# CIN tower kernel: new schedule of full and split tiles, deeper z and split rings, and the x staging buffer moved into `last`

A Trainium2 kernel in raw Bass, reviewed for correctness before it was run.

## The reference

~~~python
import numpy as np
import jax
import jax.numpy as jnp
def _softmax(x, axis=-1):
    return jax.nn.softmax(x, axis=axis)
def _gelu(x):
    return jax.nn.gelu(x, approximate=True)
def _silu(x):
    return jax.nn.silu(x)
def _sigmoid(x):
    return jax.nn.sigmoid(x)
def _layernorm(x, axis=-1, eps=1e-05):
    m = jnp.mean(x, axis=axis, keepdims=True)
    v = jnp.var(x, axis=axis, keepdims=True)
    return (x - m) / jnp.sqrt(v + eps)
def _scatter_add(tgt, idx, src, axis=0):
    return tgt.at[idx].add(src)
def _segment_sum(src, seg, n):
    return jax.ops.segment_sum(src, seg, n)
kernel_name = 'mk_dlrm_tower_d1_rec_r8_4abdee'
def setup_inputs(seed: int=0):
    np.random.seed(seed)
    _w = jnp.asarray
    def _rec_inputs():
        import jax
        import jax.numpy as jnp
        _tk = jax.random.key(seed)
        dense_ctx = jax.random.normal(jax.random.fold_in(_tk, 190), (1024, 16), jnp.float32)
        ids = jnp.stack([jax.random.randint(jax.random.fold_in(_tk, 200 + f), (1024,), 0, v, jnp.int32) for f, v in enumerate([125000, 1000, 1250, 12500, 1000, 12500, 125000, 1000, 125000, 125000, 12500, 12500, 1000, 125000, 1250, 1250, 12500, 125000, 125000, 1250, 1000, 12500, 125000, 1250, 12500, 125000, 12500, 1000, 1000, 125000, 1250, 12500, 125000, 1250, 1250, 12500, 1250, 1250, 125000])], axis=1)
        tbl_0 = 0.05 * jax.random.normal(jax.random.fold_in(_tk, 500 + 0), (125000, 16), jnp.float32)
        tbl_1 = 0.05 * jax.random.normal(jax.random.fold_in(_tk, 500 + 1), (1000, 16), jnp.float32)
        tbl_2 = 0.05 * jax.random.normal(jax.random.fold_in(_tk, 500 + 2), (1250, 16), jnp.float32)
        tbl_3 = 0.05 * jax.random.normal(jax.random.fold_in(_tk, 500 + 3), (12500, 16), jnp.float32)
        tbl_4 = 0.05 * jax.random.normal(jax.random.fold_in(_tk, 500 + 4), (1000, 16), jnp.float32)
        tbl_5 = 0.05 * jax.random.normal(jax.random.fold_in(_tk, 500 + 5), (12500, 16), jnp.float32)
        tbl_6 = 0.05 * jax.random.normal(jax.random.fold_in(_tk, 500 + 6), (125000, 16), jnp.float32)
        tbl_7 = 0.05 * jax.random.normal(jax.random.fold_in(_tk, 500 + 7), (1000, 16), jnp.float32)
        tbl_8 = 0.05 * jax.random.normal(jax.random.fold_in(_tk, 500 + 8), (125000, 16), jnp.float32)
        tbl_9 = 0.05 * jax.random.normal(jax.random.fold_in(_tk, 500 + 9), (125000, 16), jnp.float32)
        tbl_10 = 0.05 * jax.random.normal(jax.random.fold_in(_tk, 500 + 10), (12500, 16), jnp.float32)
        tbl_11 = 0.05 * jax.random.normal(jax.random.fold_in(_tk, 500 + 11), (12500, 16), jnp.float32)
        tbl_12 = 0.05 * jax.random.normal(jax.random.fold_in(_tk, 500 + 12), (1000, 16), jnp.float32)
        tbl_13 = 0.05 * jax.random.normal(jax.random.fold_in(_tk, 500 + 13), (125000, 16), jnp.float32)
        tbl_14 = 0.05 * jax.random.normal(jax.random.fold_in(_tk, 500 + 14), (1250, 16), jnp.float32)
        tbl_15 = 0.05 * jax.random.normal(jax.random.fold_in(_tk, 500 + 15), (1250, 16), jnp.float32)
        tbl_16 = 0.05 * jax.random.normal(jax.random.fold_in(_tk, 500 + 16), (12500, 16), jnp.float32)
        tbl_17 = 0.05 * jax.random.normal(jax.random.fold_in(_tk, 500 + 17), (125000, 16), jnp.float32)
        tbl_18 = 0.05 * jax.random.normal(jax.random.fold_in(_tk, 500 + 18), (125000, 16), jnp.float32)
        tbl_19 = 0.05 * jax.random.normal(jax.random.fold_in(_tk, 500 + 19), (1250, 16), jnp.float32)
        tbl_20 = 0.05 * jax.random.normal(jax.random.fold_in(_tk, 500 + 20), (1000, 16), jnp.float32)
        tbl_21 = 0.05 * jax.random.normal(jax.random.fold_in(_tk, 500 + 21), (12500, 16), jnp.float32)
        tbl_22 = 0.05 * jax.random.normal(jax.random.fold_in(_tk, 500 + 22), (125000, 16), jnp.float32)
        tbl_23 = 0.05 * jax.random.normal(jax.random.fold_in(_tk, 500 + 23), (1250, 16), jnp.float32)
        tbl_24 = 0.05 * jax.random.normal(jax.random.fold_in(_tk, 500 + 24), (12500, 16), jnp.float32)
        tbl_25 = 0.05 * jax.random.normal(jax.random.fold_in(_tk, 500 + 25), (125000, 16), jnp.float32)
        tbl_26 = 0.05 * jax.random.normal(jax.random.fold_in(_tk, 500 + 26), (12500, 16), jnp.float32)
        tbl_27 = 0.05 * jax.random.normal(jax.random.fold_in(_tk, 500 + 27), (1000, 16), jnp.float32)
        tbl_28 = 0.05 * jax.random.normal(jax.random.fold_in(_tk, 500 + 28), (1000, 16), jnp.float32)
        tbl_29 = 0.05 * jax.random.normal(jax.random.fold_in(_tk, 500 + 29), (125000, 16), jnp.float32)
        tbl_30 = 0.05 * jax.random.normal(jax.random.fold_in(_tk, 500 + 30), (1250, 16), jnp.float32)
        tbl_31 = 0.05 * jax.random.normal(jax.random.fold_in(_tk, 500 + 31), (12500, 16), jnp.float32)
        tbl_32 = 0.05 * jax.random.normal(jax.random.fold_in(_tk, 500 + 32), (125000, 16), jnp.float32)
        tbl_33 = 0.05 * jax.random.normal(jax.random.fold_in(_tk, 500 + 33), (1250, 16), jnp.float32)
        tbl_34 = 0.05 * jax.random.normal(jax.random.fold_in(_tk, 500 + 34), (1250, 16), jnp.float32)
        tbl_35 = 0.05 * jax.random.normal(jax.random.fold_in(_tk, 500 + 35), (12500, 16), jnp.float32)
        tbl_36 = 0.05 * jax.random.normal(jax.random.fold_in(_tk, 500 + 36), (1250, 16), jnp.float32)
        tbl_37 = 0.05 * jax.random.normal(jax.random.fold_in(_tk, 500 + 37), (1250, 16), jnp.float32)
        tbl_38 = 0.05 * jax.random.normal(jax.random.fold_in(_tk, 500 + 38), (125000, 16), jnp.float32)
        _rk = jax.random.fold_in(_tk, 7)
        W_top1 = 0.0606339 * jax.random.normal(jax.random.fold_in(_tk, 801), (272, 512), jnp.float32)
        W_top2 = 0.0441942 * jax.random.normal(jax.random.fold_in(_tk, 802), (512, 256), jnp.float32)
        W_top3 = 0.0625 * jax.random.normal(jax.random.fold_in(_tk, 803), (256, 1), jnp.float32)
        b_top1 = jnp.zeros((512,), jnp.float32)
        b_top2 = jnp.zeros((256,), jnp.float32)
        return (dense_ctx, ids, tbl_0, tbl_1, tbl_2, tbl_3, tbl_4, tbl_5, tbl_6, tbl_7, tbl_8, tbl_9, tbl_10, tbl_11, tbl_12, tbl_13, tbl_14, tbl_15, tbl_16, tbl_17, tbl_18, tbl_19, tbl_20, tbl_21, tbl_22, tbl_23, tbl_24, tbl_25, tbl_26, tbl_27, tbl_28, tbl_29, tbl_30, tbl_31, tbl_32, tbl_33, tbl_34, tbl_35, tbl_36, tbl_37, tbl_38, W_top1, b_top1, W_top2, b_top2, W_top3)
    dense_ctx, ids, tbl_0, tbl_1, tbl_2, tbl_3, tbl_4, tbl_5, tbl_6, tbl_7, tbl_8, tbl_9, tbl_10, tbl_11, tbl_12, tbl_13, tbl_14, tbl_15, tbl_16, tbl_17, tbl_18, tbl_19, tbl_20, tbl_21, tbl_22, tbl_23, tbl_24, tbl_25, tbl_26, tbl_27, tbl_28, tbl_29, tbl_30, tbl_31, tbl_32, tbl_33, tbl_34, tbl_35, tbl_36, tbl_37, tbl_38, W_top1, b_top1, W_top2, b_top2, W_top3 = _rec_inputs()
    def _L0_rec_setup():
        import jax, jax.numpy as jnp
        import numpy as np
        B, F, D = (1024, 39, 16)
        HIDDEN = [128, 128, 128]
        def _cin(x, Ws, bs):
            F0 = x.shape[1]
            h = x
            outs = []
            n = len(Ws)
            for i, (W, b) in enumerate(zip(Ws, bs)):
                L = W.shape[-1]
                Fk = h.shape[1]
                Wr = W.reshape(F0, Fk, L)
                z = jnp.einsum('bfd,bgd->bfgd', x, h)
                cur = jax.nn.relu(jnp.einsum('bfgd,fgl->bld', z, Wr) + b[None, :, None])
                if i != n - 1:
                    h = cur[:, :L // 2]
                    direct = cur[:, L // 2:]
                else:
                    direct = cur
                outs.append(direct)
            return jnp.concatenate(outs, axis=1).sum(-1)
        key = jax.random.key(seed)
        ks = jax.random.split(key, 8)
        x = jax.random.normal(ks[0], (B, F, D), dtype=jnp.float32)
        field_nums = [F]
        Ws, bs = ([], [])
        for i, L in enumerate(HIDDEN):
            fan_in = field_nums[0] * field_nums[-1]
            lim = np.sqrt(6.0 / fan_in)
            Ws.append(jax.random.uniform(ks[1 + i], (fan_in, L), jnp.float32, -lim, lim))
            bs.append(jnp.zeros((L,), jnp.float32))
            field_nums.append(L // 2)
        return {'x': x, 'W0': Ws[0], 'W1': Ws[1], 'W2': Ws[2], 'b0': bs[0], 'b1': bs[1], 'b2': bs[2]}
    _L0_rec_all = _L0_rec_setup()
    _L0_rec_in = {k: v for k, v in _L0_rec_all.items() if k in ('W0', 'W1', 'W2', 'b0', 'b1', 'b2')}
    del _L0_rec_all
    return {'dense_ctx': dense_ctx, 'ids': ids, 'tbl_0': tbl_0, 'tbl_1': tbl_1, 'tbl_2': tbl_2, 'tbl_3': tbl_3, 'tbl_4': tbl_4, 'tbl_5': tbl_5, 'tbl_6': tbl_6, 'tbl_7': tbl_7, 'tbl_8': tbl_8, 'tbl_9': tbl_9, 'tbl_10': tbl_10, 'tbl_11': tbl_11, 'tbl_12': tbl_12, 'tbl_13': tbl_13, 'tbl_14': tbl_14, 'tbl_15': tbl_15, 'tbl_16': tbl_16, 'tbl_17': tbl_17, 'tbl_18': tbl_18, 'tbl_19': tbl_19, 'tbl_20': tbl_20, 'tbl_21': tbl_21, 'tbl_22': tbl_22, 'tbl_23': tbl_23, 'tbl_24': tbl_24, 'tbl_25': tbl_25, 'tbl_26': tbl_26, 'tbl_27': tbl_27, 'tbl_28': tbl_28, 'tbl_29': tbl_29, 'tbl_30': tbl_30, 'tbl_31': tbl_31, 'tbl_32': tbl_32, 'tbl_33': tbl_33, 'tbl_34': tbl_34, 'tbl_35': tbl_35, 'tbl_36': tbl_36, 'tbl_37': tbl_37, 'tbl_38': tbl_38, 'W_top1': W_top1, 'b_top1': b_top1, 'W_top2': W_top2, 'b_top2': b_top2, 'W_top3': W_top3, 'L0_rec_W0': _L0_rec_in['W0'], 'L0_rec_W1': _L0_rec_in['W1'], 'L0_rec_W2': _L0_rec_in['W2'], 'L0_rec_b0': _L0_rec_in['b0'], 'L0_rec_b1': _L0_rec_in['b1'], 'L0_rec_b2': _L0_rec_in['b2']}
def reference(dense_ctx, ids, tbl_0, tbl_1, tbl_2, tbl_3, tbl_4, tbl_5, tbl_6, tbl_7, tbl_8, tbl_9, tbl_10, tbl_11, tbl_12, tbl_13, tbl_14, tbl_15, tbl_16, tbl_17, tbl_18, tbl_19, tbl_20, tbl_21, tbl_22, tbl_23, tbl_24, tbl_25, tbl_26, tbl_27, tbl_28, tbl_29, tbl_30, tbl_31, tbl_32, tbl_33, tbl_34, tbl_35, tbl_36, tbl_37, tbl_38, W_top1, b_top1, W_top2, b_top2, W_top3, L0_rec_W0, L0_rec_W1, L0_rec_W2, L0_rec_b0, L0_rec_b1, L0_rec_b2):
    import jax
    import jax.numpy as jnp
    def _L0_rec_ref(x, W0, W1, W2, b0, b1, b2):
        import jax, jax.numpy as jnp
        import numpy as np
        B, F, D = (1024, 39, 16)
        HIDDEN = [128, 128, 128]
        def _cin(x, Ws, bs):
            F0 = x.shape[1]
            h = x
            outs = []
            n = len(Ws)
            for i, (W, b) in enumerate(zip(Ws, bs)):
                L = W.shape[-1]
                Fk = h.shape[1]
                Wr = W.reshape(F0, Fk, L)
                z = jnp.einsum('bfd,bgd->bfgd', x, h)
                cur = jax.nn.relu(jnp.einsum('bfgd,fgl->bld', z, Wr) + b[None, :, None])
                if i != n - 1:
                    h = cur[:, :L // 2]
                    direct = cur[:, L // 2:]
                else:
                    direct = cur
                outs.append(direct)
            return jnp.concatenate(outs, axis=1).sum(-1)
        return _cin(x, [W0, W1, W2], [b0, b1, b2])
    e = jnp.stack([tbl_0[ids[:, 0]], tbl_1[ids[:, 1]], tbl_2[ids[:, 2]], tbl_3[ids[:, 3]], tbl_4[ids[:, 4]], tbl_5[ids[:, 5]], tbl_6[ids[:, 6]], tbl_7[ids[:, 7]], tbl_8[ids[:, 8]], tbl_9[ids[:, 9]], tbl_10[ids[:, 10]], tbl_11[ids[:, 11]], tbl_12[ids[:, 12]], tbl_13[ids[:, 13]], tbl_14[ids[:, 14]], tbl_15[ids[:, 15]], tbl_16[ids[:, 16]], tbl_17[ids[:, 17]], tbl_18[ids[:, 18]], tbl_19[ids[:, 19]], tbl_20[ids[:, 20]], tbl_21[ids[:, 21]], tbl_22[ids[:, 22]], tbl_23[ids[:, 23]], tbl_24[ids[:, 24]], tbl_25[ids[:, 25]], tbl_26[ids[:, 26]], tbl_27[ids[:, 27]], tbl_28[ids[:, 28]], tbl_29[ids[:, 29]], tbl_30[ids[:, 30]], tbl_31[ids[:, 31]], tbl_32[ids[:, 32]], tbl_33[ids[:, 33]], tbl_34[ids[:, 34]], tbl_35[ids[:, 35]], tbl_36[ids[:, 36]], tbl_37[ids[:, 37]], tbl_38[ids[:, 38]]], axis=1)
    z = _L0_rec_ref(e, L0_rec_W0, L0_rec_W1, L0_rec_W2, L0_rec_b0, L0_rec_b1, L0_rec_b2)
    z = z.reshape(z.shape[0], -1)
    h = jnp.concatenate([z, dense_ctx], axis=1)
    h = jnp.maximum(h @ W_top1 + b_top1, 0.0)
    h = jnp.maximum(h @ W_top2 + b_top2, 0.0)
    y = h @ W_top3
    return y
_drawn_inputs = setup_inputs
def setup_inputs(seed=0):
    import zlib
    import numpy as np
    out = dict(_drawn_inputs(seed))
    spreads = {'b_top1': (0.0, 2.0),
     'b_top2': (0.0, 2.0),
     'L0_rec_b0': (0.0, 0.333),
     'L0_rec_b1': (0.0, 0.48),
     'L0_rec_b2': (0.0, 0.8)}
    factors = {'tbl_0': 8.0,
     'tbl_1': 8.0,
     'tbl_2': 8.0,
     'tbl_3': 8.0,
     'tbl_4': 8.0,
     'tbl_5': 8.0,
     'tbl_6': 8.0,
     'tbl_7': 8.0,
     'tbl_8': 8.0,
     'tbl_9': 8.0,
     'tbl_10': 8.0,
     'tbl_11': 8.0,
     'tbl_12': 8.0,
     'tbl_13': 8.0,
     'tbl_14': 8.0,
     'tbl_15': 8.0,
     'tbl_16': 8.0,
     'tbl_17': 8.0,
     'tbl_18': 8.0,
     'tbl_19': 8.0,
     'tbl_20': 8.0,
     'tbl_21': 8.0,
     'tbl_22': 8.0,
     'tbl_23': 8.0,
     'tbl_24': 8.0,
     'tbl_25': 8.0,
     'tbl_26': 8.0,
     'tbl_27': 8.0,
     'tbl_28': 8.0,
     'tbl_29': 8.0,
     'tbl_30': 8.0,
     'tbl_31': 8.0,
     'tbl_32': 8.0,
     'tbl_33': 8.0,
     'tbl_34': 8.0,
     'tbl_35': 8.0,
     'tbl_36': 8.0,
     'tbl_37': 8.0,
     'tbl_38': 8.0,
     'L0_rec_W0': 8.0,
     'L0_rec_W1': 5.651,
     'L0_rec_W2': 4.837,
     'dense_ctx': 8.0}
    for name, (base, spread) in spreads.items():
        noise = np.random.default_rng([zlib.crc32(name.encode()), seed]).standard_normal(out[name].shape)
        drawn = base * np.exp(spread * noise) if base else spread * noise
        out[name] = jnp.asarray(drawn.astype(out[name].dtype))
    for name, factor in factors.items():
        out[name] = (out[name] * factor).astype(out[name].dtype)
    return out
~~~

## The kernel before

This version passed the check below.

~~~python
from contextlib import ExitStack
import concourse.bass as bass
from concourse import mybir
F32 = mybir.dt.float32
I32 = mybir.dt.int32
U32 = mybir.dt.uint32
ALU = mybir.AluOpType
ACT = mybir.ActivationFunctionType
AX = mybir.AxisListType
P = 128
B, F, D, L = 1024, 39, 16, 128
H = L // 2
NB = B // P
HD = D // 2
N = HD * P
BK = 512
NBK = N // BK
NST = 2 * NB
K = 3
SH = (F + 1) // 2
T0 = -(-SH // K)
R0 = K * F
XR = F + T0 * K - 1
T1 = -(-F // 2)
DN = 16
M1, M2 = 512, 256
F32R = mybir.dt.float32r
KINDS0 = "FDFFDFF"
KINDS1 = "".join("G" if t % 2 == 0 else "D" if t % 6 == 3 else "F" for t in range(T1))
KINDS = {0: KINDS0, 1: KINDS1, 2: KINDS1}
ROUND = T0 + 2 * T1
PAIR = 2 * ROUND
HEAD = T0 + T1
ROUND_KINDS = KINDS[0] + KINDS[2] + KINDS[1]
HEAD_KINDS = KINDS[0] + KINDS[1]
PAIR_KINDS = ROUND_KINDS + ROUND_KINDS
LAST_KINDS = ROUND_KINDS + KINDS[2]
RING = 4
SPLIT_RING = 3
XS_RING = 3
LAG_SUB = 2
LAG_READ = 3
def kind(kinds, i):
    return kinds[i] if i >= 0 else HEAD_KINDS[i + HEAD]
def splits(kinds, i, which="DG"):
    if i >= 0:
        return sum(k in which for k in kinds[:i + 1])
    return -sum(k in which for k in HEAD_KINDS[i + 1 + HEAD:])
def total(which, j):
    return sum(k in which for k in HEAD_KINDS) + j * sum(k in which for k in PAIR_KINDS)
def slot(i):
    return i % RING if i >= 0 else (PAIR + i) % RING
def split_slot(kinds, i):
    n = splits(kinds, i) - 1
    return n % SPLIT_RING if n >= 0 else (splits(PAIR_KINDS, PAIR - 1) + n) % SPLIT_RING
def before(i):
    m = i - 1
    while slot(m) != slot(i):
        m -= 1
    return m
def split_before(kinds, i):
    m = i - 1
    while m >= -HEAD and (kind(kinds, m) == "F" or split_slot(kinds, m) != split_slot(kinds, i)):
        m -= 1
    return m if m >= -HEAD else None
def start(j):
    return HEAD + PAIR * j
def rows1(t):
    return P if 2 * t + 1 < F else H
def which_tile(kinds, i):
    if i < 0:
        i += HEAD
        return (0, i) if i < T0 else (1, i - T0)
    if kinds is LAST_KINDS and i >= ROUND:
        return 2, i - ROUND
    i %= ROUND
    return (0, i) if i < T0 else (2, i - T0) if i < T0 + T1 else (1, i - T0 - T1)
def cin_tower(nc, dense, ids, tables, w_top1, b_top1, w_top2, b_top2, w_top3, w0, w1, w2, b0, b1, b2, out):
    xT = nc.dram_tensor("xT", [NB, 2, XR, N], F32, kind="Internal").ap()
    w0_cols = nc.dram_tensor("w0_cols", [F, XR, L], F32, kind="Internal").ap()
    w0_rows = nc.dram_tensor("w0_rows", [XR, F, L], F32, kind="Internal").ap()
    with ExitStack() as ctx:
        def sb(name, shape, dt=F32):
            return ctx.enter_context(nc.sbuf_tensor(name, shape, dt))
        def sem(name):
            return ctx.enter_context(nc.semaphore(name))
        curA, curB, h1, h2 = [ctx.enter_context(nc.psum_tensor(n, [P, N], F32)) for n in ("curA", "curB", "h1", "h2")]
        ident = sb("ident", [P, P])
        idx = sb("idx", [P, F], I32)
        emb = sb("emb", [P, F * D])
        dn = sb("dn", [P, NB, DN])
        xc = sb("xc", [F, N])
        xk = sb("xk", [R0, N])
        xs = sb("xs", [R0, XS_RING, N])
        xr = sb("xr", [P, T1, N])
        z = sb("z", [P, RING, N])
        zh = sb("zh", [P, SPLIT_RING, N], F32R)
        zl = sb("zl", [P, SPLIT_RING, N], F32R)
        direct = sb("direct", [P, N])
        last = sb("last", [P, N])
        zA = sb("zA", [P, B])
        zB = sb("zB", [P, B])
        sumA = sb("sumA", [P, P])
        sumB = sb("sumB", [P, P])
        bias0 = sb("bias0", [P, 1])
        bias1 = sb("bias1", [P, 1])
        bias2 = sb("bias2", [P, 1])
        bt1 = sb("bt1", [P, M1 // P])
        bt2 = sb("bt2", [P, M2 // P])
        wt3 = sb("wt3", [P, M2 // P])
        wf = {n: sb(f"wf{n}", [P, KINDS[n].count("F"), L]) for n in KINDS}
        wh = {n: sb(f"wh{n}", [P, len(KINDS[n]) - KINDS[n].count("F"), L], F32R) for n in KINDS}
        wl = {n: sb(f"wl{n}", [P, len(KINDS[n]) - KINDS[n].count("F"), L], F32R) for n in KINDS}
        def full_at(n, t):
            return KINDS[n][:t].count("F")
        def split_at(n, t):
            return t - full_at(n, t)
        per = N // L
        stage = {0: xr[:, 0:1, :].rearrange("p a (t l) -> p (a t) l", l=L)[:, 0:T0, :],
                 1: xr[:, 2:2 + -(-T1 // per), :].rearrange("p a (t l) -> p (a t) l", l=L)[:, 0:T1, :],
                 2: xr[:, 5:5 + -(-T1 // per), :].rearrange("p a (t l) -> p (a t) l", l=L)[:, 0:T1, :]}
        w0t = xr[:, 1:2, :].rearrange("p a (t l) -> p (a t) l", l=L)[:, 0:T0, :]
        emb1 = zB[:, 0:F * D]
        hid1 = xr[:, 0:M1 // P, :]
        hid2 = xr[:, 4:4 + M2 // P, :]
        y = xr[0:1, 6, :]
        wA = xr[:, 7, 0:M1]
        wB = xr[:, 7, M1:2 * M1]
        wC = xr[0:DN, 8, 0:M1]
        wt2 = xr[:, 9, :].rearrange("p (k n) -> p k n", n=M2)
        zC = xr[0:DN, 10, :]
        TOP_SLOTS = 11
        ident_zeroed = sem("ident_zeroed")
        ident_ready = sem("ident_ready")
        idx_loaded = sem("idx_loaded")
        gathered = sem("gathered")
        emb_copied = sem("emb_copied")
        small_loaded = sem("small_loaded")
        weights_loaded = sem("weights_loaded")
        w0_copied = sem("w0_copied")
        w0_zeroed = sem("w0_zeroed")
        w0_loaded = sem("w0_loaded")
        w0_summed = sem("w0_summed")
        w_hi = sem("w_hi")
        w_lo = sem("w_lo")
        transposed = sem("transposed")
        xc_copied = sem("xc_copied")
        xT_written = [sem(f"xT_written{h}") for h in range(2)]
        xk_loaded = sem("xk_loaded")
        xs_loaded = [sem(f"xs_loaded{r}") for r in range(XS_RING)]
        xr_loaded = [sem(f"xr_loaded{q}") for q in range(T1 // 2)]
        z_ready = sem("z_ready")
        hi_ready = sem("hi_ready")
        lo_dve = sem("lo_dve")
        lo_pool = sem("lo_pool")
        z_used = sem("z_used")
        read0 = sem("read0")
        read1 = sem("read1")
        read2 = sem("read2")
        sum_done = sem("sum_done")
        add_done = sem("add_done")
        top_loaded = sem("top_loaded")
        dense_turned = sem("dense_turned")
        dense_copied = sem("dense_copied")
        top_done = sem("top_done")
        top_read = sem("top_read")
        out_written = sem("out_written")
        block = ctx.enter_context(nc.Block())
        @block.gpsimd
        def _(pool):
            def load_ids(b):
                pool.dma_start(idx[:, :], ids[bass.ds(b * P, P), :]).then_inc(idx_loaded, 16)
            def gather(f, to):
                nc.gpsimd.indirect_dma_start(
                    out=to[:, f * D:(f + 1) * D], out_offset=None, in_=tables[f],
                    in_offset=bass.IndirectOffsetOnAxis(ap=idx[:, f:f + 1].bitcast(U32), axis=0),
                ).then_inc(gathered, 16)
            def subtract(kinds, j, i):
                if kind(kinds, i) == "G":
                    r = rows1(which_tile(kinds, i)[1])
                    q = split_slot(kinds, i)
                    pool.wait_ge(hi_ready, total("DG", j) + splits(kinds, i))
                    nc.gpsimd.tensor_tensor(zl[0:r, q, :], z[0:r, slot(i), :], zh[0:r, q, :],
                                            ALU.subtract).then_inc(lo_pool, 1)
            load_ids(0)
            nc.gpsimd.memset(ident[:], 1.0).then_inc(ident_zeroed, 1)
            pool.wait_ge(idx_loaded, 16)
            for f in range(F):
                gather(f, emb)
            pool.wait_ge(ident_zeroed, 1)
            nc.gpsimd.affine_select(out=ident[:], in_=ident[:], compare_op=ALU.is_equal, fill=0.0, base=0,
                                    pattern=[[-1, P]], channel_multiplier=1).then_inc(ident_ready, 1)
            pool.wait_ge(gathered, 16 * F)
            load_ids(1)
            pool.wait_ge(idx_loaded, 32)
            f = 0
            while f < F - T1:
                gather(f, emb1)
                f += 1
            for i in range(-HEAD, 0):
                if i >= -T1:
                    gather(f, emb1)
                    f += 1
                subtract(PAIR_KINDS, 0, i)
            def turn(kinds, j, gathers):
                f = 0
                first, step = 22, (PAIR - 26) / F
                for i in range(len(kinds)):
                    subtract(kinds, j, i)
                    if gathers and i == first:
                        pool.wait_ge(gathered, 16 * F * (j + 2))
                        pool.wait_ge(transposed, 4 * (j + 2))
                        load_ids(j + 2)
                    if gathers and i == first + 1:
                        pool.wait_ge(idx_loaded, 16 * (j + 3))
                        pool.nop(nofuse=True)
                    while gathers and f < F and i >= first + 1 + f * step:
                        gather(f, emb)
                        f += 1
                assert not gathers or f == F
            with pool.Fori(0, NB - 2) as j:
                turn(PAIR_KINDS, j, True)
            turn(PAIR_KINDS, NB - 2, False)
            turn(LAST_KINDS, NB - 1, False)
        @block.sync
        def _(sp):
            w0v = w0.rearrange("(f g) l -> f g l", f=F)
            sp.dma_start(w0_cols[:, 0:F, :], w0v).then_inc(w0_copied, 16)
            sp.dma_start(w0_cols[:, F:XR, :], w0v[:, 0:XR - F, :]).then_inc(w0_copied, 16)
            sp.dma_start(w0_rows[0:F, :, :], w0v).then_inc(w0_copied, 16)
            sp.dma_start(w0_rows[F:XR, :, :], w0v[0:XR - F, :, :]).then_inc(w0_copied, 16)
            full = P * (T1 - 1)
            for w, n, cols in ((w1, 1, ((0, H, H), (H, 0, H))), (w2, 2, ((0, 0, L),))):
                for to, fr, m in cols:
                    sp.dma_start(stage[n][:, 0:T1 - 1, to:to + m],
                                 w[0:full, fr:fr + m].rearrange("(t p) l -> p t l", p=P)).then_inc(weights_loaded, 16)
                    sp.dma_start(stage[n][0:H, T1 - 1, to:to + m],
                                 w[full:full + H, fr:fr + m]).then_inc(weights_loaded, 16)
            with nc.allow_non_contiguous_dma(reason="a few small columns"):
                sp.dma_start(bias0[:, :], b0.rearrange("(l o) -> l o", o=1)).then_inc(small_loaded, 16)
                b1v = b1.rearrange("(l o) -> l o", o=1)
                sp.dma_start(bias1[0:H, :], b1v[H:L, :]).then_inc(small_loaded, 16)
                sp.dma_start(bias1[H:L, :], b1v[0:H, :]).then_inc(small_loaded, 16)
                sp.dma_start(bias2[:, :], b2.rearrange("(l o) -> l o", o=1)).then_inc(small_loaded, 16)
                sp.dma_start(bt1[:, :], b_top1.rearrange("(m p) -> p m", p=P)).then_inc(small_loaded, 16)
                sp.dma_start(bt2[:, :], b_top2.rearrange("(m p) -> p m", p=P)).then_inc(small_loaded, 16)
                sp.dma_start(wt3[:, :], w_top3.rearrange("(m p) o -> p (m o)", p=P)).then_inc(small_loaded, 16)
                sp.dma_start(dn[:, :, :], dense.rearrange("(j p) c -> p j c", p=P)).then_inc(small_loaded, 16)
            sp.wait_ge(w0_copied, 64)
            sp.wait_ge(w0_zeroed, 1)
            for t in range(T0):
                for k in range(K):
                    s = K * t + k
                    if s < SH:
                        cols = bass.AP(w0_cols.tensor, s * L, [[(XR + 1) * L, F], [1, L]])
                        sp.dma_start(stage[0][k:R0:K, t, :], cols).then_inc(w0_loaded, 16)
                    if 0 < s < SH:
                        rows = bass.AP(w0_rows.tensor, s * F * L, [[(F + 1) * L, F], [1, L]])
                        sp.dma_start(w0t[k:R0:K, t, :], rows).then_inc(w0_loaded, 16)
            def load_xk(b, half):
                for k in range(K):
                    src = bass.AP(xT.tensor, (2 * b + half) * XR * N, [[N, F], [1, N]])
                    sp.dma_start(xk[k:R0:K, :], src).then_inc(xk_loaded, 16)
            def load_xs(t, b, half):
                for k in range(K):
                    src = bass.AP(xT.tensor, ((2 * b + half) * XR + K * t + k) * N, [[N, F], [1, N]])
                    sp.dma_start(xs[k:R0:K, t % XS_RING, :], src).then_inc(xs_loaded[t % XS_RING], 16)
            def load_xr(q, b, half):
                for par in range(2):
                    n = 2 if 4 * q + 2 + par < F else 1
                    src = bass.AP(xT.tensor, ((2 * b + half) * XR + 4 * q + par) * N, [[0, H], [2 * N, n], [1, N]])
                    sp.dma_start(xr[par * H:par * H + H, 2 * q:2 * q + n, :], src).then_inc(xr_loaded[q], 16)
            def first_xs(b, half):
                load_xk(b, half)
                for t in range(XS_RING):
                    load_xs(t, b, half)
            def round_loads(s, j, i, b, half, b2, half2):
                for t in range(XS_RING, T0):
                    sp.wait_ge(z_ready, start(j) + i + t - XS_RING + 1)
                    load_xs(t, b, half)
                for q in range(T1 // 2):
                    sp.wait_ge(z_ready, start(j) + i + T0 + 2 * q + 2)
                    load_xr(q, b, half)
                if b2 is not None:
                    sp.wait_ge(xT_written[half2], 32 * (b2 + 1))
                    first_xs(b2, half2)
            sp.wait_ge(xT_written[0], 32)
            first_xs(0, 0)
            sp.wait_ge(w_lo, sum(len(k) - k.count("F") for k in KINDS.values()))
            sp.wait_ge(w_hi, sum(len(k) for k in KINDS.values()))
            for t in range(XS_RING, T0):
                sp.wait_ge(z_ready, t - XS_RING + 1)
                load_xs(t, 0, 0)
                load_xr(t - XS_RING, 0, 0)
            for q in range(T0 - XS_RING, T1 // 2):
                load_xr(q, 0, 0)
            sp.wait_ge(z_ready, T0)
            sp.wait_ge(xT_written[1], 32)
            first_xs(0, 1)
            with sp.Fori(0, NB - 1) as j:
                round_loads(2 * j, j, 0, j, 1, j + 1, 0)
                round_loads(2 * j + 1, j, ROUND, j + 1, 0, j + 1, 1)
            round_loads(NST - 2, NB - 1, 0, NB - 1, 1, None, None)
            sp.wait_ge(z_ready, start(NB - 1) + ROUND + TOP_SLOTS)
            sp.dma_start(wA[0:H, :], w_top1[H:2 * H, :]).then_inc(top_loaded, 16)
            sp.dma_start(wA[H:P, :], w_top1[0:H, :]).then_inc(top_loaded, 16)
            sp.dma_start(wB[:, :], w_top1[P:2 * P, :]).then_inc(top_loaded, 16)
            sp.dma_start(wC[:, :], w_top1[2 * P:2 * P + DN, :]).then_inc(top_loaded, 16)
            sp.dma_start(wt2[:, :, :], w_top2.rearrange("(k p) n -> p k n", p=P)).then_inc(top_loaded, 16)
            sp.wait_ge(top_read, 14)
            sp.dma_start(out.rearrange("b o -> o b"), y).then_inc(out_written, 16)
            sp.wait_ge(out_written, 16)
        @block.vector
        def _(dve):
            nc.vector.memset(xr[:, 0:2, :], 0.0).then_inc(w0_zeroed, 1)
            def weight_lo(n, t, m):
                dve.wait_ge(w_hi, m + 1)
                dst, q = wl[n], split_at(n, t)
                nc.vector.tensor_tensor(dst[:, q, :], stage[n][:, t, :], wh[n][:, q, :], ALU.subtract).then_inc(w_lo, 1)
            dve.wait_ge(w0_loaded, 16 * (2 * SH - 1))
            nc.vector.tensor_tensor(stage[0], stage[0], w0t, ALU.add).then_inc(w0_summed, 1)
            m = 0
            for n in (1, 2, 0):
                for t in range(len(KINDS[n])):
                    if KINDS[n][t] != "F":
                        weight_lo(n, t, m)
                    m += 1
            def product(kinds, j, i, s):
                n, t = which_tile(kinds, i)
                m = before(i)
                if m >= -HEAD and kind(kinds, m) == "G":
                    dve.wait_ge(lo_pool, total("G", j) + splits(kinds, m, "G"))
                if m >= -HEAD and kind(kinds, m) == "D":
                    dve.wait_ge(lo_dve, total("D", j) + splits(kinds, m, "D"))
                if m >= -HEAD and kind(kinds, m) == "F":
                    dve.wait_ge(z_used, start(j) + m + 1)
                if n == 0:
                    if t == 0:
                        dve.wait_ge(xk_loaded, 16 * K * (s + 1))
                    r, loads = t % XS_RING, len(range(t % XS_RING, T0, XS_RING))
                    dve.wait_ge(xs_loaded[r], 16 * K * (loads * s + t // XS_RING + 1))
                    nc.vector.tensor_tensor(z[0:R0, slot(i), :], xk[:, :], xs[:, r, :], ALU.mult).then_inc(z_ready, 1)
                else:
                    if t == 0 and n == 1:
                        dve.wait_ge(read0, 3 * (s + 1))
                    if t == 0 and n == 2:
                        dve.wait_ge(read1, 3 * (s + 1))
                    if t % 2 == 0 and n == 1:
                        dve.wait_ge(xr_loaded[t // 2], 32 * (s + 1))
                    r, h = rows1(t), h1 if n == 1 else h2
                    nc.vector.tensor_tensor(z[0:r, slot(i), :], xr[0:r, t, :], h[0:r, :], ALU.mult).then_inc(z_ready, 1)
            def subtract(kinds, j, i):
                if i >= -HEAD and kind(kinds, i) == "D":
                    n, t = which_tile(kinds, i)
                    r = R0 if n == 0 else rows1(t)
                    q = split_slot(kinds, i)
                    dve.wait_ge(hi_ready, total("DG", j) + splits(kinds, i))
                    nc.vector.tensor_tensor(zl[0:r, q, :], z[0:r, slot(i), :], zh[0:r, q, :],
                                            ALU.subtract).then_inc(lo_dve, 1)
            def sum_d(src, s, half, b, which, total_, part):
                dst = total_[:, bass.ds(b * P, P)]
                nc.vector.tensor_reduce(part[:] if half else dst, src[:].rearrange("p (d b) -> p b d", d=HD),
                                        AX.X, ALU.add).then_inc(sum_done, 1)
                if half:
                    dve.wait_ge(sum_done, 2 * s + 1 + which)
                    nc.vector.tensor_tensor(dst, dst, part[:], ALU.add).then_inc(add_done, 1)
            def round_(kinds, s, j, i0, b, half):
                for u in range(ROUND):
                    i = i0 + u
                    if u == T0:
                        dve.wait_ge(read1, 3 * (s + 1))
                        sum_d(direct, s, half, b, 0, zA, sumA)
                    if u == T0 + T1 + 8:
                        dve.wait_ge(read2, s + 1)
                        sum_d(last, s, half, b, 1, zB, sumB)
                    product(kinds, j, i, s if T0 <= u < T0 + T1 else s + 1)
                    subtract(kinds, j, i - LAG_SUB)
            for i in range(-HEAD, 0):
                product(PAIR_KINDS, 0, i, 0)
                subtract(PAIR_KINDS, 0, i - LAG_SUB)
            with dve.Fori(0, NB - 1) as j:
                round_(PAIR_KINDS, 2 * j, j, 0, j, 0)
                round_(PAIR_KINDS, 2 * j + 1, j, ROUND, j, 1)
            round_(LAST_KINDS, NST - 2, NB - 1, 0, NB - 1, 0)
            for i in range(ROUND, ROUND + T1 + LAG_SUB):
                if i < ROUND + T1:
                    product(LAST_KINDS, NB - 1, i, NST - 1)
                subtract(LAST_KINDS, NB - 1, i - LAG_SUB)
            dve.wait_ge(read1, 3 * NST)
            sum_d(direct, NST - 1, 1, NB - 1, 0, zA, sumA)
            dve.wait_ge(read2, NST)
            sum_d(last, NST - 1, 1, NB - 1, 1, zB, sumB)
        @block.scalar
        def _(act):
            def weight_hi(n, t):
                if KINDS[n][t] == "F":
                    dst = wf[n][:, full_at(n, t), :]
                else:
                    dst = wh[n][:, split_at(n, t), :]
                r = P if n == 0 else rows1(t)
                nc.scalar.activation(dst[0:r, :], stage[n][0:r, t, :], ACT.Copy).then_inc(w_hi, 1)
            act.wait_ge(weights_loaded, 16 * 6)
            for n in (1, 2, 0):
                if n == 0:
                    act.wait_ge(w0_summed, 1)
                for t in range(len(KINDS[n])):
                    weight_hi(n, t)
            def hi(kinds, j, i):
                if kind(kinds, i) != "F":
                    n, t = which_tile(kinds, i)
                    r = R0 if n == 0 else rows1(t)
                    act.wait_ge(z_ready, start(j) + i + 1)
                    m = split_before(kinds, i)
                    if m is not None:
                        act.wait_ge(z_used, start(j) + m + 1)
                    nc.scalar.activation(zh[0:r, split_slot(kinds, i), :], z[0:r, slot(i), :],
                                         ACT.Copy).then_inc(hi_ready, 1)
            def copy_xc(b, half, cur):
                if half == 1:
                    act.wait_ge(xT_written[0], 32 * (b + 1))
                elif b is not 0:
                    act.wait_ge(xT_written[1], 32 * b)
                for r in range(2):
                    act.wait_ge(transposed, 4 * b + 2 * half + r + 1)
                    nc.scalar.activation(xc[:, r * BK:(r + 1) * BK], cur[0:F, r * BK:(r + 1) * BK],
                                         ACT.Copy).then_inc(xc_copied, 1)
                act.wait_ge(xc_copied, 4 * b + 2 * half + 2)
                to = xT[bass.ds(b, 1), half, :, :].rearrange("o f c -> (o f) c")
                act.dma_start(to[0:F, :], xc[:, :]).then_inc(xT_written[half], 16)
                act.dma_start(to[F:XR, :], xc[0:XR - F, :]).then_inc(xT_written[half], 16)
            def relu(dst, src, bias, done):
                nc.scalar.activation(dst, src, ACT.Relu, bias=bias).then_inc(done, 1)
            def take0(s, cur):
                relu(h1[0:H, :], cur[0:H, :], bias0[0:H, :], read0)
                relu(h1[H:P, :], cur[0:H, :], bias0[0:H, :], read0)
                if s is not 0:
                    act.wait_ge(sum_done, 2 * s - 1)
                relu(direct[H:P, :], cur[H:P, :], bias0[H:P, :], read0)
            def take1(cur):
                relu(h2[0:H, :], cur[H:P, :], bias1[H:P, :], read1)
                relu(h2[H:P, :], cur[H:P, :], bias1[H:P, :], read1)
                relu(direct[0:H, :], cur[0:H, :], bias1[0:H, :], read1)
            def take2(cur):
                relu(last[:, :], cur[:, :], bias2[:, :], read2)
            copy_xc(0, 0, curA)
            copy_xc(0, 1, curB)
            act.wait_ge(small_loaded, 16 * 8)
            for i in range(-HEAD, 0):
                hi(PAIR_KINDS, 0, i)
                if i == -T1 - 1:
                    act.wait_ge(z_used, T0)
                    take0(0, curA)
            act.wait_ge(gathered, 2 * 16 * F)
            act.wait_ge(transposed, 4)
            nc.scalar.activation(emb[:, :], emb1, ACT.Copy).then_inc(emb_copied, 1)
            def round_(kinds, s, j, i0, cur, other, b_next):
                for u in range(ROUND):
                    i = i0 + u
                    hi(kinds, j, i)
                    if u == LAG_READ - 1:
                        act.wait_ge(z_used, start(j) + i0)
                        take1(other)
                    if u == T0 - 1 + LAG_READ:
                        act.wait_ge(z_used, start(j) + i0 + T0)
                        take0(s + 1, cur)
                    if b_next is not None and u in (T0 + 7, T0 + 13):
                        copy_xc(b_next, int(u == T0 + 13), cur)
                    if u == T0 + T1 - 1 + LAG_READ:
                        act.wait_ge(z_used, start(j) + i0 + T0 + T1)
                        take2(other)
            with act.Fori(0, NB - 1) as j:
                round_(PAIR_KINDS, 2 * j, j, 0, curA, curB, j + 1)
                round_(PAIR_KINDS, 2 * j + 1, j, ROUND, curB, curA, None)
            j = NB - 1
            round_(LAST_KINDS, NST - 2, j, 0, curA, curB, None)
            act.wait_ge(z_used, start(j) + ROUND)
            take1(curA)
            for i in range(ROUND, ROUND + T1):
                hi(LAST_KINDS, j, i)
                if i == ROUND + 16:
                    act.wait_ge(dense_turned, 1)
                    nc.scalar.activation(zC, h1[0:DN, :], ACT.Copy).then_inc(dense_copied, 1)
            act.wait_ge(z_used, start(j) + ROUND + T1)
            take2(curB)
            ps = (h1, curA, h2, curB)
            g = 0
            for n in range(NBK):
                for m in range(M1 // P):
                    act.wait_ge(top_done, g + 1)
                    relu(hid1[:, m, n * BK:(n + 1) * BK], ps[g // 2][:, (g % 2) * BK:(g % 2 + 1) * BK],
                         bt1[:, m:m + 1], top_read)
                    g += 1
            for n in range(NBK):
                for m in range(M2 // P):
                    act.wait_ge(top_done, g + 1)
                    relu(hid2[:, m, n * BK:(n + 1) * BK], ps[(g % 8) // 2][:, (g % 2) * BK:(g % 2 + 1) * BK],
                         bt2[:, m:m + 1], top_read)
                    g += 1
            for n in range(NBK):
                act.wait_ge(top_done, g + 1)
                nc.scalar.activation(y[:, n * BK:(n + 1) * BK], ps[(g % 8) // 2][0:1, (g % 2) * BK:(g % 2 + 1) * BK],
                                     ACT.Copy).then_inc(top_read, 1)
                g += 1
        @block.tensor
        def _(pe):
            def transposes(half, cur):
                ev = emb[:, :].rearrange("p (f d) -> p f d", d=D)
                for r in range(2):
                    for c in range(4):
                        mm = nc.tensor.transpose(cur[0:F, r * BK + c * P:r * BK + (c + 1) * P],
                                                 ev[:, :, HD * half + 4 * r + c], ident[:, :])
                    mm.then_inc(transposed, 1)
            def contract(kinds, j, i, cur, tiles):
                n, t = which_tile(kinds, i)
                r = R0 if n == 0 else rows1(t)
                first, stop = t == 0, t == tiles - 1
                def passes(w, v, start_, stop_):
                    for b in range(NBK):
                        mm = nc.tensor.matmul(cur[:, b * BK:(b + 1) * BK], w[0:r, :], v[0:r, b * BK:(b + 1) * BK],
                                              start=start_, stop=stop_)
                    return mm
                if kind(kinds, i) == "F":
                    pe.wait_ge(z_ready, start(j) + i + 1)
                    mm = passes(wf[n][:, full_at(n, t), :], z[:, slot(i), :], first, stop)
                else:
                    q, w = split_slot(kinds, i), split_at(n, t)
                    pe.wait_ge(hi_ready, total("DG", j) + splits(kinds, i))
                    passes(wl[n][:, w, :], zh[:, q, :], first, False)
                    passes(wh[n][:, w, :], zh[:, q, :], False, False)
                    lo = lo_dve if kind(kinds, i) == "D" else lo_pool
                    pe.wait_ge(lo, total(kind(kinds, i), j) + splits(kinds, i, kind(kinds, i)))
                    mm = passes(wh[n][:, w, :], zl[:, q, :], False, stop)
                mm.then_inc(z_used, 1)
            pe.wait_ge(ident_ready, 1)
            pe.wait_ge(gathered, 16 * F)
            transposes(0, curA)
            transposes(1, curB)
            pe.wait_ge(w_hi, sum(len(k) for k in KINDS.values()))
            pe.wait_ge(w_lo, sum(len(k) - k.count("F") for k in KINDS.values()))
            pe.wait_ge(xc_copied, 4)
            for i in range(-HEAD, 0):
                if i < -T1:
                    contract(PAIR_KINDS, 0, i, curA, T0)
                else:
                    contract(PAIR_KINDS, 0, i, curB, T1)
            def round_(kinds, s, j, i0, cur, other, b_next):
                if s is not 0:
                    pe.wait_ge(read2, s)
                for u in range(T0):
                    contract(kinds, j, i0 + u, cur, T0)
                pe.wait_ge(read1, 3 * (s + 1))
                for u in range(T0, T0 + T1):
                    contract(kinds, j, i0 + u, other, T1)
                    if b_next is not None and u == T0 + 4:
                        pe.wait_ge(read0, 3 * (s + 2))
                        pe.wait_ge(emb_copied, 1)
                        pe.wait_ge(gathered, 16 * F * (b_next + 1))
                        pe.nop(nofuse=True)
                        transposes(0, cur)
                    if b_next is not None and u == T0 + 10:
                        pe.wait_ge(xc_copied, 4 * b_next + 2)
                        pe.nop(nofuse=True)
                        transposes(1, cur)
                pe.wait_ge(read0, 3 * (s + 2))
                if b_next is not None:
                    pe.wait_ge(xc_copied, 4 * b_next + 4)
                for u in range(T0 + T1, ROUND):
                    contract(kinds, j, i0 + u, cur, T1)
            with pe.Fori(0, NB - 1) as j:
                round_(PAIR_KINDS, 2 * j, j, 0, curA, curB, j + 1)
                round_(PAIR_KINDS, 2 * j + 1, j, ROUND, curB, curA, None)
            j = NB - 1
            round_(LAST_KINDS, NST - 2, j, 0, curA, curB, None)
            pe.wait_ge(read2, NST - 1)
            for i in range(ROUND, ROUND + T1):
                contract(LAST_KINDS, j, i, curB, T1)
                if i == ROUND + 13:
                    for c in range(NB):
                        mm = nc.tensor.transpose(h1[0:DN, c * P:(c + 1) * P], dn[:, c, :], ident[:, :])
                    mm.then_inc(dense_turned, 1)
            ps = (h1, curA, h2, curB)
            def bank(g):
                return ps[(g % 8) // 2][:, (g % 2) * BK:(g % 2 + 1) * BK]
            pe.wait_ge(top_loaded, 16 * 5)
            pe.wait_ge(dense_copied, 1)
            pe.wait_ge(read1, 3 * NST)
            pe.wait_ge(add_done, 2 * NB - 2)
            g = 0
            for n in range(NBK):
                if n == 1:
                    pe.wait_ge(read2, NST)
                    pe.wait_ge(add_done, 2 * NB)
                for m in range(M1 // P):
                    parts = ((wA, zA), (wB, zB), (wC, zC))
                    for q, (w, v) in enumerate(parts):
                        mm = nc.tensor.matmul(bank(g), w[:, m * P:(m + 1) * P], v[:, n * BK:(n + 1) * BK],
                                              start=(q == 0), stop=(q == len(parts) - 1))
                    mm.then_inc(top_done, 1)
                    g += 1
            for n in range(NBK):
                pe.wait_ge(top_read, (n + 1) * (M1 // P))
                for m in range(M2 // P):
                    if g - 8 >= (n + 1) * (M1 // P):
                        pe.wait_ge(top_read, g - 7)
                    for q in range(M1 // P):
                        mm = nc.tensor.matmul(bank(g), wt2[:, q, m * P:(m + 1) * P], hid1[:, q, n * BK:(n + 1) * BK],
                                              start=(q == 0), stop=(q == M1 // P - 1))
                    mm.then_inc(top_done, 1)
                    g += 1
            for n in range(NBK):
                pe.wait_ge(top_read, NBK * M1 // P + (n + 1) * (M2 // P))
                for q in range(M2 // P):
                    mm = nc.tensor.matmul(bank(g)[0:1, :], wt3[:, q:q + 1], hid2[:, q, n * BK:(n + 1) * BK],
                                          start=(q == 0), stop=(q == M2 // P - 1))
                mm.then_inc(top_done, 1)
                g += 1
_TBL = [f"tbl_{f}" for f in range(F)]
_INS = (["dense_ctx", "ids"] + _TBL + ["W_top1", "b_top1", "W_top2", "b_top2", "W_top3"]
        + ["L0_rec_W0", "L0_rec_W1", "L0_rec_W2", "L0_rec_b0", "L0_rec_b1", "L0_rec_b2"])
def kernel(**inputs):
    import numpy as _np
    import concourse.bacc as _bacc
    from concourse import mybir as _mybir
    from concourse.bass_utils import run_bass_kernel_spmd as _run
    nc = _bacc.Bacc("TRN2", target_bir_lowering=False, num_devices=1)
    arrays, aps = {}, {}
    for name in _INS:
        a = _np.ascontiguousarray(inputs[name])
        arrays[f"in_{name}_dram"] = a
        aps[name] = nc.dram_tensor(f"in_{name}_dram", a.shape, _mybir.dt.from_np(a.dtype), kind="ExternalInput").ap()
    out = nc.dram_tensor("out_0_dram", (B, 1), F32, kind="ExternalOutput").ap()
    args = [aps["dense_ctx"], aps["ids"], [aps[n] for n in _TBL]] + [aps[n] for n in _INS[2 + F:]]
    cin_tower(nc, *args, out)
    r = _run(nc, [arrays], core_ids=[0])
    return r.results[0]["out_0_dram"]
~~~

## The change

The change rebalances the contraction tiles between full fp32 passes ("F") and hi/lo split passes whose low part is computed on the Vector engine ("D") or on GpSimd ("G"). GpSimd now also takes some tiles of the first CIN layer. `RING` grows from 4 to 5 and `SPLIT_RING` from 3 to 4 so that the engines can run further apart. To pay for the SBUF, `xc` becomes a view of `last`, with a wait on `xT_written[1]` before `take2`, and the head spreads its gathers over all 27 tiles.

~~~diff
--- before.py
+++ after.py
@@ -24,20 +24,20 @@
 T1 = -(-F // 2)
 DN = 16
 M1, M2 = 512, 256
 F32R = mybir.dt.float32r
-KINDS0 = "FDFFDFF"
-KINDS1 = "".join("G" if t % 2 == 0 else "D" if t % 6 == 3 else "F" for t in range(T1))
+KINDS0 = "FDFGFDG"
+KINDS1 = "GFDFGFGFDFGFGDFGFDGF"
 KINDS = {0: KINDS0, 1: KINDS1, 2: KINDS1}
 ROUND = T0 + 2 * T1
 PAIR = 2 * ROUND
 HEAD = T0 + T1
 ROUND_KINDS = KINDS[0] + KINDS[2] + KINDS[1]
 HEAD_KINDS = KINDS[0] + KINDS[1]
 PAIR_KINDS = ROUND_KINDS + ROUND_KINDS
 LAST_KINDS = ROUND_KINDS + KINDS[2]
-RING = 4
-SPLIT_RING = 3
+RING = 5
+SPLIT_RING = 4
 XS_RING = 3
 LAG_SUB = 2
 LAG_READ = 3
 def kind(kinds, i):
@@ -88,17 +88,17 @@
         ident = sb("ident", [P, P])
         idx = sb("idx", [P, F], I32)
         emb = sb("emb", [P, F * D])
         dn = sb("dn", [P, NB, DN])
-        xc = sb("xc", [F, N])
         xk = sb("xk", [R0, N])
         xs = sb("xs", [R0, XS_RING, N])
         xr = sb("xr", [P, T1, N])
         z = sb("z", [P, RING, N])
         zh = sb("zh", [P, SPLIT_RING, N], F32R)
         zl = sb("zl", [P, SPLIT_RING, N], F32R)
         direct = sb("direct", [P, N])
         last = sb("last", [P, N])
+        xc = last[0:F, :]
         zA = sb("zA", [P, B])
         zB = sb("zB", [P, B])
         sumA = sb("sumA", [P, P])
         sumB = sb("sumB", [P, P])
@@ -193,15 +193,14 @@
             pool.wait_ge(gathered, 16 * F)
             load_ids(1)
             pool.wait_ge(idx_loaded, 32)
             f = 0
-            while f < F - T1:
+            while f < F - HEAD:
                 gather(f, emb1)
                 f += 1
             for i in range(-HEAD, 0):
-                if i >= -T1:
-                    gather(f, emb1)
-                    f += 1
+                gather(f, emb1)
+                f += 1
                 subtract(PAIR_KINDS, 0, i)
             def turn(kinds, j, gathers):
                 f = 0
                 first, step = 22, (PAIR - 26) / F
@@ -439,9 +438,11 @@
             def take1(cur):
                 relu(h2[0:H, :], cur[H:P, :], bias1[H:P, :], read1)
                 relu(h2[H:P, :], cur[H:P, :], bias1[H:P, :], read1)
                 relu(direct[0:H, :], cur[0:H, :], bias1[0:H, :], read1)
-            def take2(cur):
+            def take2(cur, b=None):
+                if b is not None:
+                    act.wait_ge(xT_written[1], 32 * (b + 1))
                 relu(last[:, :], cur[:, :], bias2[:, :], read2)
             copy_xc(0, 0, curA)
             copy_xc(0, 1, curB)
             act.wait_ge(small_loaded, 16 * 8)
@@ -466,9 +467,9 @@
                     if b_next is not None and u in (T0 + 7, T0 + 13):
                         copy_xc(b_next, int(u == T0 + 13), cur)
                     if u == T0 + T1 - 1 + LAG_READ:
                         act.wait_ge(z_used, start(j) + i0 + T0 + T1)
-                        take2(other)
+                        take2(other, b_next)
             with act.Fori(0, NB - 1) as j:
                 round_(PAIR_KINDS, 2 * j, j, 0, curA, curB, j + 1)
                 round_(PAIR_KINDS, 2 * j + 1, j, ROUND, curB, curA, None)
             j = NB - 1
~~~

## The check

The check is the build for the chip, then a run in the instruction-level simulator with its race detector on. The run must end, and the outputs must be finite and agree with the reference within bounds. The ways it can end:

A. it passes
B. a data race: two accesses to the same memory (SBUF, PSUM or DRAM) that nothing orders, a PSUM bank conflict among them
C. a semaphore race: a wait that different increments can meet, or an increment or clear that is not ordered with a wait and can change what the wait sees
D. deadlock or hang: instructions wait on each other for ever, whether the build finds the cycle, the simulator stops, or the run times out
E. NaN or inf turns up in an output or on the way
F. wrong values: finite, but they differ from the reference by more than the check allows
G. a read of memory that was never written or still holds another tile's data, or an access out of bounds
H. the build refuses the kernel: no space, an operand or instruction that the hardware rules do not allow, or a check of the builder such as low-precision accumulation
I. the chip stops the program with an error

## The review, before the run

**Head ordering, the least trusted place.** T0 = 7, T1 = 20 and HEAD = 27, so layer 0 is i = -27..-21 and layer 1 starts at i = -20. `KINDS0 = "FDFGFDG"` puts a D at t = 5, which is i = -22. The old string had its last D at t = 4, i = -23.

The Vector engine runs `product(PAIR_KINDS, 0, i, 0)` and then `subtract(PAIR_KINDS, 0, i - LAG_SUB)` with `LAG_SUB = 2`. The low part of i = -22 is therefore issued in iteration -20, after `product(-20)`.

- `product(-20)` is n = 1, t = 0, so it executes `dve.wait_ge(read0, 3 * (s + 1))`, which is `read0` ≥ 3.
- Only `take0(0, curA)` raises `read0` that far. ACT reaches it after `act.wait_ge(z_used, T0)`, which is `z_used` ≥ 7.
- `z_used` = 7 needs PE to finish i = -22. That tile waits for `lo_dve` ≥ `total("D", 0) + splits` = 6 - 4 = 2.
- The second `lo_dve` increment is `subtract(-22)`, queued behind the blocked `product(-20)`.

This is a closed cycle: DVE waits for ACT, ACT for PE, and PE for DVE. Ring depth does not help, because the order within the DVE stream causes it. The old D at t = 4 had its subtract in iteration -21, ahead of the wait.

**The same pattern in steady state.** In a round, tile u = 5 is subtracted at u = 7, after a wait on `read1`. `take1` supplies that at u = 2 and needs only the previous round's tiles. Layer 1's last D is t = 17, subtracted two tiles later, before the layer ends. Only the head closes the loop.

**GpSimd rows.** Pool's `subtract` still has `r = rows1(which_tile(kinds, i)[1])`, which gives 128 for the new layer-0 G tiles at t = 3 and t = 6. The product and the hi copy write only R0 = 117 rows. At i = -24 the tile uses z slot 0 for the first time, so rows 117..127 of `z` and `zh` were never written, and the subtract reads them to fill the same rows of `zl`. PE reads `zl[0:117]`, so these rows reach no result. It matters only if the simulator stops on such a read or such a result. That would come before the hang, since PE needs this subtract to get past t = 3.

**`xc` aliasing `last`.**
- The layer-2 sum of step s-1 is `sum_done` number 2s. `take0(s+1)` at u = 9 waits for 2s+1, ahead of `copy_xc` at u = 14 and `take2` at u = 29. Safe.
- The DMAs out of `xc` finish before `take2`, through `act.wait_ge(xT_written[1], 32 * (b + 1))`. ACT issued those DMAs itself at u = 20, so this adds no cycle.
- Rounds without `b_next` have no such DMA in flight.

**Rings.** PAIR = 94 and 94 % 5 = 4. Across a pair boundary the z reuse distance is 4 for i = 0..3, 9 for i = 4, and 5 elsewhere. Every D subtract at that distance is already earlier in the stream. A pair holds 52 splits, a multiple of 4, so split slots line up. `zh` reuse waits for `z_used`, and `zl` follows from that.

**Space.** The tensors sum to about 210,100 bytes per partition. The Trainium skill's SBUF page gives about 208 KiB usable (212,992 bytes), so this fits with under 3 KiB left. Keeping a separate `xc` would not have fitted.

**Gathers and weights.** 12 gathers up front plus 27 in the head is 39. KINDS1 has 20 entries: 9 F, 4 D, 7 G. t = 19 stays F, so `weight_lo` never reads its unloaded half. Stage 0 is zeroed on all partitions.

**Numerics.** The three-pass split is unchanged; only its assignment moves.

A 0.02, B 0.03, C 0.01, D 0.62, E 0.15, F 0.01, G 0.14, H 0.02, I 0.00

Forecast: D

## The result

The version read memory that it had not written, or went out of bounds.

~~~text
RuntimeError: Attempt to read data for sbuf tensor z (id: 13) accessed memory that's partially uninitialized
~~~

## The repair

A later version passed the same check. Against the failing version:

~~~diff
--- before.py
+++ after.py
@@ -177,7 +177,8 @@
                 ).then_inc(gathered, 16)
             def subtract(kinds, j, i):
                 if kind(kinds, i) == "G":
-                    r = rows1(which_tile(kinds, i)[1])
+                    n, t = which_tile(kinds, i)
+                    r = R0 if n == 0 else rows1(t)
                     q = split_slot(kinds, i)
                     pool.wait_ge(hi_ready, total("DG", j) + splits(kinds, i))
                     nc.gpsimd.tensor_tensor(zl[0:r, q, :], z[0:r, slot(i), :], zh[0:r, q, :],
@@ -374,17 +375,26 @@
                         sum_d(last, s, half, b, 1, zB, sumB)
                     product(kinds, j, i, s if T0 <= u < T0 + T1 else s + 1)
                     subtract(kinds, j, i - LAG_SUB)
-            for i in range(-HEAD, 0):
+            for i in range(-HEAD, -T1):
                 product(PAIR_KINDS, 0, i, 0)
                 subtract(PAIR_KINDS, 0, i - LAG_SUB)
+            for i in range(-T1 - LAG_SUB, -T1):
+                subtract(PAIR_KINDS, 0, i)
+            for i in range(-T1, 0):
+                product(PAIR_KINDS, 0, i, 0)
+                if i - LAG_SUB >= -T1:
+                    subtract(PAIR_KINDS, 0, i - LAG_SUB)
             with dve.Fori(0, NB - 1) as j:
                 round_(PAIR_KINDS, 2 * j, j, 0, j, 0)
                 round_(PAIR_KINDS, 2 * j + 1, j, ROUND, j, 1)
             round_(LAST_KINDS, NST - 2, NB - 1, 0, NB - 1, 0)
+            for i in range(ROUND - LAG_SUB, ROUND):
+                subtract(LAST_KINDS, NB - 1, i)
             for i in range(ROUND, ROUND + T1 + LAG_SUB):
                 if i < ROUND + T1:
                     product(LAST_KINDS, NB - 1, i, NST - 1)
-                subtract(LAST_KINDS, NB - 1, i - LAG_SUB)
+                if i - LAG_SUB >= ROUND:
+                    subtract(LAST_KINDS, NB - 1, i - LAG_SUB)
             dve.wait_ge(read1, 3 * NST)
             sum_d(direct, NST - 1, 1, NB - 1, 0, zA, sumA)
             dve.wait_ge(read2, NST)
~~~

## Which parts matter

Each of these was run through the same check:

- the repair without its part at lines 384 to 384 (from `for i in range(ROUND, ROUND + T1 + LAG_SUB):`) of the failing version: passed the check
- the repair without its part at lines 387 to 387 (from `subtract(LAST_KINDS, NB - 1, i - LAG_SUB)`) of the failing version: passed the check
- only the part of the repair at lines 180 to 180 (from `r = rows1(which_tile(kinds, i)[1])`) of the failing version: deadlocked ("DeadlockException: Deadlock detected! / simulate(): machine quiescent with 44 timeline(s) still parked — deadlock: /   core 0 I-1543: parked on SemWait { wait: SyncWait { sync_type: semaphore, id: 136, ant_name: Some("read0"), wait_mode: sem_ge_imm, wait_value: Some(3), wait_reg: None }, receive_overhead_ns: 11 }")
- the repair without its part at lines 377 to 380 (from `for i in range(-HEAD, 0):`) of the failing version: deadlocked ("DeadlockException: Deadlock detected! / simulate(): machine quiescent with 44 timeline(s) still parked — deadlock: /   core 0 I-1543: parked on SemWait { wait: SyncWait { sync_type: semaphore, id: 136, ant_name: Some("read0"), wait_mode: sem_ge_imm, wait_value: Some(3), wait_reg: None }, receive_overhead_ns: 11 }")
- only the part of the repair at lines 377 to 380 (from `for i in range(-HEAD, 0):`) of the failing version: read memory that it had not written, or went out of bounds, as before
- only the part of the repair at lines 384 to 384 (from `for i in range(ROUND, ROUND + T1 + LAG_SUB):`) of the failing version: read memory that it had not written, or went out of bounds, as before

## Why

**The failing read.** The change put "G" tiles into the first CIN layer: `KINDS0 = "FDFGFDG"` has them at t = 3 and t = 6. The old string `"FDFFDFF"` had none, so GpSimd's `subtract` had only met layer-1 and layer-2 tiles, for which its row count was right:

`r = rows1(which_tile(kinds, i)[1])`

This drops the layer number. For t = 3, `2 * t + 1` is 7, below `F` = 39, so r = 128. The producers use fewer rows: the Vector engine writes `z[0:R0, slot(i), :]` and ScalarE uses `r = R0 if n == 0 else rows1(t)`, with `R0` = 3 × 39 = 117.

HEAD is 27, so t = 3 is i = -24. Its slot is (94 - 24) % 5 = 0. The tiles before it, i = -27, -26 and -25, use slots 2, 3 and 4, so rows 117..127 of slot 0 have never been written when GpSimd reads `z[0:r, slot(i), :]`. `zh` has the same gap, but `z` is the first operand and the one the tool names. The message names no instruction; that t = 3 comes first is read from the code.

**A second fault behind it.** In the head, the Vector engine runs `product` for i and then `subtract` for i - 2. In iteration i = -20, `product` waits for `read0` ≥ 3, and the subtract of D tile i = -22 stands after that wait.

ScalarE raises `read0` in `take0(0, curA)`, which follows `act.wait_ge(z_used, T0)`, that is 7. PE's tile i = -22 is its sixth and needs `lo_dve` ≥ 6 - 4 = 2, which is the increment of that queued subtract. DVE waits for ACT, ACT for PE, and PE for DVE.

This comes later, because PE cannot pass i = -24 until GpSimd's subtract has run.

**What the repair does.**
- Line 180 sets `r = R0 if n == 0 else rows1(t)`. GpSimd then reads only written rows, which cures the fault. With this part alone the version deadlocks on `read0` with wait value 3. With only the part at 377 to 380, the uninitialised read returns.
- Lines 377 to 380 split the head loop, so the subtract of i = -22 is issued before layer 1's first product; the call for i = -21, a "G" tile, does nothing on the Vector engine. That cures the cycle. The repair without this part deadlocks. Both parts are needed to pass.
- Lines 384 and 387 have nothing to do with either fault. The repair passed without each of them. The two subtracts they move are for layer-1 t = 18 and t = 19, which are "G" and "F" in `KINDS1`, and the Vector engine's `subtract` does nothing for those kinds.

The smallest repair by this reasoning is line 180 plus 377 to 380, with both tail parts left out together (not run).

## On a chip

By the code the extra read alone would not change the result: it puts unknown values into rows 117..127 of `zl`, and PE reads only `v[0:r, ...]` with r = 117 for that layer. The version would still hang on a chip, because the head's semaphore waits form a cycle; the Trainium skill's page on debugging hangs lists an unsatisfiable set of waits as a cause. No run on a chip is shown.

## The review in hindsight

The review named the cause and chose another letter. It quoted `r = rows1(which_tile(kinds, i)[1])`, worked out 128 rows against `R0` = 117, placed the first use at i = -24 in z slot 0, and said rows 117..127 were never written.

The step that went wrong is what followed "It matters only if the simulator stops on such a read or such a result." It was right that the value reaches no result, but it left that condition open and weighed it as unlikely. In this check a read like this one, of memory that was never written, is a failure in its own right, whatever becomes of the value. The review then noted that this "would come before the hang, since PE needs this subtract to get past t = 3". With that order established, the forecast should have gone to the read; instead it gave G 0.14 and D 0.62.

The deadlock it described is real. The run with only line 180 repaired parks on `read0` with wait value 3, as its trace of the head predicted, but this fault is second in time.

## What to carry to other kernels

When a kind of tile moves to an engine that never handled it, compare that engine's row count with what the producers write for the new tile. A helper that was right for every old case may leave one out, and in the simulator most reads of an unwritten row are an error even if no later engine uses the value.

When work is issued a fixed lag behind, check that no wait falls between a producer and its lagged partner that itself depends on the partner. When two faults are found, order them in time, because a run that stops at one fault does not report those that would come after it.
